# Fused attention and sparse-FFN kernel: feature-split schedule, causal masking of the score tiles, weight splitting on GpSimd, and the semaphores between attention and FFN

A Trainium2 kernel in raw Bass, reviewed for correctness before it was run.

## The reference

~~~python
import numpy as np
import jax
import jax.numpy as jnp
def _softmax(x, axis=-1):
    return jax.nn.softmax(x, axis=axis)
def _gelu(x):
    return jax.nn.gelu(x, approximate=True)
def _silu(x):
    return jax.nn.silu(x)
def _sigmoid(x):
    return jax.nn.sigmoid(x)
def _layernorm(x, axis=-1, eps=1e-05):
    m = jnp.mean(x, axis=axis, keepdims=True)
    v = jnp.var(x, axis=axis, keepdims=True)
    return (x - m) / jnp.sqrt(v + eps)
def _scatter_add(tgt, idx, src, axis=0):
    return tgt.at[idx].add(src)
def _segment_sum(src, seg, n):
    return jax.ops.segment_sum(src, seg, n)
kernel_name = 'mk_seq_postln_d1_jaxref_r8_01cee5'
def setup_inputs(seed: int=0):
    np.random.seed(seed)
    _w = jnp.asarray
    def _L0_attn_setup():
        import jax, jax.numpy as jnp
        import numpy as np
        H, NS = (16, 8)
        key = jax.random.key(seed)
        ks = jax.random.split(key, 8)
        B, S, Dm = (1, 256, 256)
        hd = Dm // H
        return {'hidden_states': jax.random.normal(ks[0], (B, S, Dm), jnp.float32), 'Wq': jax.random.normal(ks[1], (Dm, Dm), jnp.float32) * 0.02, 'Wk': jax.random.normal(ks[2], (Dm, Dm), jnp.float32) * 0.02, 'Wv': jax.random.normal(ks[3], (Dm, Dm), jnp.float32) * 0.02, 'Wo': jax.random.normal(ks[4], (Dm, Dm), jnp.float32) * 0.02, 'splat_positions': jax.random.normal(ks[5], (H, NS, hd), jnp.float32) * 0.02, 'splat_directions': jax.random.normal(ks[6], (H, NS, hd), jnp.float32) * 0.02, 'splat_log_scales': jnp.full((H, NS), np.float32(np.log(0.8)), jnp.float32), 'splat_log_amplitudes': jnp.full((H, NS), np.float32(-np.log(NS)), jnp.float32), 'directional_strength': jnp.float32(0.4), 'position_sensitivity': jnp.float32(0.3), 'gsa_strength': jnp.float32(-4.0)}
    _L0_attn_in = _L0_attn_setup()
    def _L0_ffn_setup():
        import jax, jax.numpy as jnp
        import numpy as np
        def _sparsify_2to4(h):
            B, S, I = h.shape
            g = h.reshape(B, S, I // 4, 4)
            a = jnp.abs(g)
            _, idx = jax.lax.top_k(a, 2)
            pos = jnp.arange(4)
            mask = (pos == idx[..., 0:1]) | (pos == idx[..., 1:2])
            return (g * mask.astype(g.dtype)).reshape(B, S, I)
        key = jax.random.key(seed)
        k1, k2, k3, k4 = jax.random.split(key, 4)
        B, S, H, I = (4, 256, 256, 1024)
        x = jax.random.normal(k1, (B, S, H), dtype=jnp.float32)
        w_gate = jax.random.normal(k2, (H, I), dtype=jnp.float32) / np.sqrt(H)
        w_up = jax.random.normal(k3, (H, I), dtype=jnp.float32) / np.sqrt(H)
        w_down = jax.random.normal(k4, (I, H), dtype=jnp.float32) / np.sqrt(I)
        return {'x': x, 'w_gate': w_gate, 'w_up': w_up, 'w_down': w_down}
    _L0_ffn_in = _L0_ffn_setup()
    _d = {'L0_attn_hidden_states': _L0_attn_in['hidden_states'], 'L0_attn_Wq': _L0_attn_in['Wq'], 'L0_attn_Wk': _L0_attn_in['Wk'], 'L0_attn_Wv': _L0_attn_in['Wv'], 'L0_attn_Wo': _L0_attn_in['Wo'], 'L0_attn_splat_positions': _L0_attn_in['splat_positions'], 'L0_attn_splat_directions': _L0_attn_in['splat_directions'], 'L0_attn_splat_log_scales': _L0_attn_in['splat_log_scales'], 'L0_attn_splat_log_amplitudes': _L0_attn_in['splat_log_amplitudes'], 'L0_attn_directional_strength': _L0_attn_in['directional_strength'], 'L0_attn_position_sensitivity': _L0_attn_in['position_sensitivity'], 'L0_attn_gsa_strength': _L0_attn_in['gsa_strength'], 'L0_ffn_w_gate': _L0_ffn_in['w_gate'], 'L0_ffn_w_up': _L0_ffn_in['w_up'], 'L0_ffn_w_down': _L0_ffn_in['w_down']}
    _x0 = _d['L0_attn_hidden_states']
    _d['L0_attn_hidden_states'] = jax.random.normal(jax.random.fold_in(jax.random.key(seed), 1), (1, 1024, 256), dtype=_x0.dtype)
    del _x0
    return _d
def reference(L0_attn_hidden_states, L0_attn_Wq, L0_attn_Wk, L0_attn_Wv, L0_attn_Wo, L0_attn_splat_positions, L0_attn_splat_directions, L0_attn_splat_log_scales, L0_attn_splat_log_amplitudes, L0_attn_directional_strength, L0_attn_position_sensitivity, L0_attn_gsa_strength, L0_ffn_w_gate, L0_ffn_w_up, L0_ffn_w_down):
    def _L0_attn_ref(hidden_states, Wq, Wk, Wv, Wo, splat_positions, splat_directions, splat_log_scales, splat_log_amplitudes, directional_strength, position_sensitivity, gsa_strength):
        import jax, jax.numpy as jnp
        import numpy as np
        H, NS = (16, 8)
        B, S, Dm = hidden_states.shape
        Hn, Ns, hd = splat_positions.shape
        def heads(x):
            return x.reshape(B, S, Hn, hd).transpose(0, 2, 1, 3)
        q = heads(hidden_states @ Wq.T)
        k = heads(hidden_states @ Wk.T)
        v = heads(hidden_states @ Wv.T)
        scores = jnp.einsum('bhid,bhjd->bhij', q, k) / jnp.sqrt(jnp.float32(hd))
        mask = jnp.tril(jnp.ones((S, S), bool))
        neg = jnp.finfo(scores.dtype).min
        def out_proj(attn):
            o = jnp.einsum('bhij,bhjd->bhid', attn, v)
            return o.transpose(0, 2, 1, 3).reshape(B, S, Dm) @ Wo.T
        std_out = out_proj(jax.nn.softmax(jnp.where(mask, scores, neg), axis=-1))
        scales = jnp.exp(splat_log_scales)
        amps = jnp.exp(splat_log_amplitudes)
        dirn = splat_directions / (jnp.linalg.norm(splat_directions, axis=-1, keepdims=True) + 1e-08)
        def splat_feats(x):
            diff = x[:, :, :, None, :] - splat_positions[None, :, None, :, :]
            gauss = jnp.exp(-0.5 * jnp.sum(diff * diff, -1) / (scales ** 2)[None, :, None, :])
            dirp = jnp.tanh(jnp.einsum('bhsnd,hnd->bhsn', diff, dirn))
            return (gauss, dirp)
        qg, qd = splat_feats(q)
        kg, kd = splat_feats(k)
        amp_b = amps[None, :, None, :]
        splat_attn = jnp.einsum('bhin,bhjn->bhij', amp_b * qg, kg) + directional_strength * jnp.einsum('bhin,bhjn->bhij', amp_b * qg * qd, kg * kd)
        gsa_scores = scores + position_sensitivity * splat_attn
        gsa_out = out_proj(jax.nn.softmax(jnp.where(mask, gsa_scores, neg), axis=-1))
        blend = jnp.minimum(jnp.float32(0.03), jax.nn.sigmoid(gsa_strength) * 0.15)
        return (1.0 - blend) * std_out + blend * gsa_out
    def _L0_ffn_ref(x, w_gate, w_up, w_down):
        import jax, jax.numpy as jnp
        import numpy as np
        def _sparsify_2to4(h):
            B, S, I = h.shape
            g = h.reshape(B, S, I // 4, 4)
            a = jnp.abs(g)
            _, idx = jax.lax.top_k(a, 2)
            pos = jnp.arange(4)
            mask = (pos == idx[..., 0:1]) | (pos == idx[..., 1:2])
            return (g * mask.astype(g.dtype)).reshape(B, S, I)
        h = jax.nn.silu(jnp.einsum('bsh,hi->bsi', x, w_gate)) * jnp.einsum('bsh,hi->bsi', x, w_up)
        h_sparse = _sparsify_2to4(h)
        return jnp.einsum('bsi,ih->bsh', h_sparse, w_down)
    x = L0_attn_hidden_states
    x = _layernorm(x + _L0_attn_ref(x, L0_attn_Wq, L0_attn_Wk, L0_attn_Wv, L0_attn_Wo, L0_attn_splat_positions, L0_attn_splat_directions, L0_attn_splat_log_scales, L0_attn_splat_log_amplitudes, L0_attn_directional_strength, L0_attn_position_sensitivity, L0_attn_gsa_strength), axis=-1)
    x = _layernorm(x + _L0_ffn_ref(x, L0_ffn_w_gate, L0_ffn_w_up, L0_ffn_w_down), axis=-1)
    return x
_drawn_inputs = setup_inputs
def setup_inputs(seed=0):
    import zlib
    import numpy as np
    out = dict(_drawn_inputs(seed))
    spreads = {'L0_attn_splat_log_scales': (-0.2231435477733612, 0.6),
     'L0_attn_splat_log_amplitudes': (-2.079441547393799, 0.6)}
    factors = {'L0_attn_Wq': 8.0,
     'L0_attn_Wk': 8.0,
     'L0_attn_Wv': 3.762,
     'L0_attn_Wo': 3.835,
     'L0_attn_splat_positions': 8.0,
     'L0_attn_splat_directions': 8.0}
    for name, (base, spread) in spreads.items():
        noise = np.random.default_rng([zlib.crc32(name.encode()), seed]).standard_normal(out[name].shape)
        drawn = base * np.exp(spread * noise) if base else spread * noise
        out[name] = jnp.asarray(drawn.astype(out[name].dtype))
    for name, factor in factors.items():
        out[name] = (out[name] * factor).astype(out[name].dtype)
    return out
~~~

## The kernel before

This version read memory that it had not written, or went out of bounds:

~~~text
RuntimeError: Attempt to read data for sbuf tensor feat_hik (id: 42) accessed memory that's uninitialized
~~~

Parts that the change does not touch are left out, as marked.

~~~python
from contextlib import ExitStack
import concourse.bass as bass
from concourse import mybir
F32 = mybir.dt.float32
F32R = mybir.dt.float32r
BF16 = mybir.dt.bfloat16
ALU = mybir.AluOpType
ACT = mybir.ActivationFunctionType
AX = mybir.AxisListType.X
P = 128
BANK = 512
EPS = 1e-5
MASKED = -1e30
def build_kernel(nc, X, WQ, WK, WV, WO, POS, DIR, LSC, LAM, DST, PSE, GSA, WG, WU, WD, OUT):
    _, S, D = X.shape
    H, NS, HD = POS.shape
    I = WG.shape[1]
    T = S // P
    KC = D // P
    PAIRS = H // KC
    HPC = H // KC
    G = S // BANK
    TPG = BANK // P
    SPL = 2 * NS
    assert KC == 2 and SPL == HD and HPC * HD == P and G == 2
    ROWS = 3 * (HD + SPL)
    MROW = ROWS
    SROWS = ROWS + 4
    NB = 3
    NP = 3
    SETS = I // (4 * P)
    HC = I // P
    SCALE = float(HD) ** -0.5
    steps = [(p, g, kt) for p in range(PAIRS) for g in range(G) for kt in range(TPG * (g + 1))]
    SPP = len(steps) // PAIRS
    masked_steps = [s for s, (p, g, kt) in enumerate(steps) if kt >= TPG * g]
    def q_offset(g, kt):
        return max(0, kt - TPG * g) * P
    def row_items(p):
        return [("max", p, hh, i, c) for hh in range(KC) for i in range(T) for c in range(i // TPG + 1)]
    per_pair = len(row_items(0))
    cost_t = [BANK - min(q_offset(g, kt), BANK // 2) for _, g, kt in steps]
    stream = [it for p in range(PAIRS) for it in row_items(p)]
    cost_m = [BANK if (i // TPG) > c or i % TPG == 3 else P * (i % TPG + 1) for _, _, _, i, c in stream]
    LEAD = 8
    before = stream[:per_pair] + [("turn_max", 0)] + stream[per_pair:per_pair + LEAD]
    at_step = [[] for _ in steps]
    sent = per_pair + LEAD
    total_t, total_m = float(sum(cost_t)), float(sum(cost_m))
# ... lines 50 to 74 left out
    with ExitStack() as ctx:
        def sem(name):
            return ctx.enter_context(nc.semaphore(name))
        def sb(name, shape, dt, own=ctx, **kw):
            return own.enter_context(nc.sbuf_tensor(name, shape, dt, **kw))
        ps = ctx.enter_context(nc.psum_tensor("ps", [P, 8, BANK], F32))
# ... lines 81 to 162 left out
        wins = sb("wins", [P, 4, BANK], BF16)
        x_loaded, w_loaded, spl_loaded = sem("x_loaded"), sem("w_loaded"), sem("spl_loaded")
        consts = sem("consts")
        ident_cast = sem("ident_cast")
        spl_act, spl_dve = sem("spl_act"), sem("spl_dve")
        spread, by_row = sem("spread"), sem("by_row")
        a_pe, a_act, a_dve = sem("a_pe"), sem("a_act"), sem("a_dve")
        lin_read = sem("lin_read")
        feat_f, feat_h, feat_l = sem("feat_f"), sem("feat_h"), sem("feat_l")
        v_done = sem("v_done")
        reused = sem("reused")
        st_loaded = [sem(f"st_loaded{b}") for b in range(NB)]
        m_loaded = sem("m_loaded")
        ring_full, ring_free = sem("ring_full"), sem("ring_free")
        rows_ready = sem("rows_ready")
        s_full, exp_done = sem("s_full"), sem("exp_done")
        mask_done, pv_done, o_evac = sem("mask_done"), sem("pv_done"), sem("o_evac")
        chain = sem("chain")
        raw_loaded = [sem(f"raw_loaded{n}") for n in range(3)]
        prep = sem("prep")
        f_pe, f_act, f_dve = sem("f_pe"), sem("f_act"), sem("f_dve")
        var_ready, std_ready, y_ready = sem("var_ready"), sem("std_ready"), sem("y_ready")
        gate_ready, hid_ready, mag_ready = sem("gate_ready"), sem("hid_ready"), sem("mag_ready")
        sparse_ready, sparse_hi, sparse_lo = sem("sparse_ready"), sem("sparse_hi"), sem("sparse_lo")
        out_ready, stored = sem("out_ready"), sem("stored")
        A_USES = ([("xt", b) for b in range(4)] + [("wt", 0), ("wt", 1), ("bt", 0), ("bt", 1)]
                  + [("proj", 0, hf, c) for hf in range(2) for c in range(2)] + [("wt", 2)]
                  + [(k, 0, hf, c) for hf in range(2) for c in range(2) for k in ("gauss", "dirp")]
                  + [("proj", 1, hf, c) for hf in range(2) for c in range(2)]
                  + [("v", 0), ("v", 1)]
                  + [(k, 1, hf, c) for hf in range(2) for c in range(2) for k in ("gauss", "dirp")]
                  + [("v", 2), ("v", 3), ("wt", 3)])
        A_READ = {"xt": "ad", "wt": "ad", "bt": "d", "proj": "ad", "gauss": "a", "dirp": "a", "v": "a"}
        F_USES = ([("at", b) for b in range(4)] + [("wo", b) for b in range(4)] + [("yt", b) for b in range(4)]
                  + [(k, 0, s, c) for s in range(SETS) for c in range(4) for k in ("gate", "up")]
                  + [(k, 1, 0, c) for c in range(4) for k in ("gate", "up")]
                  + [("down", 0), ("down", 1)]
                  + [(k, 1, s, c) for s in range(1, SETS) for c in range(4) for k in ("gate", "up")]
                  + [("down", 2), ("down", 3)])
        F_READ = {"at": "ad", "wo": "d", "yt": "ad", "gate": "a", "up": "d", "down": "d"}
        def counted(uses, read, who):
            out = [0]
            for u in uses:
                out.append(out[-1] + (who in read[u[0]]))
            return out
        A_ACT, A_DVE = counted(A_USES, A_READ, "a"), counted(A_USES, A_READ, "d")
        F_ACT, F_DVE = counted(F_USES, F_READ, "a"), counted(F_USES, F_READ, "d")
        a_index = {u: n for n, u in enumerate(A_USES)}
        f_index = {u: n for n, u in enumerate(F_USES)}
        def bank_free(pe, uses, read, acts, dves, act_sem, dve_sem, n):
            if n >= 8:
                if "a" in read[uses[n - 8][0]]:
                    pe.wait_ge(act_sem, acts[n - 7])
                if "d" in read[uses[n - 8][0]]:
                    pe.wait_ge(dve_sem, dves[n - 7])
        block = ctx.enter_context(nc.Block())
        @block.sync
        def _(sp):
            xv = X[0].rearrange("(t p) d -> p t d", p=P)
            sp.dma_start(x_sb[:, 0:4, :], xv[:, 0:4, :]).then_inc(x_loaded, 16)
            sp.dma_start(x_sb[:, 4:8, :], xv[:, 4:8, :]).then_inc(x_loaded, 16)
            def stack(p):
                b, r = p % NB, HD * p
                parts = ((q_st[b], base_hi[0], 0), (q_st[b], base_hi[0], 1), (q_st[b], base_lo[0], 2),
# ... lines 227 to 230 left out
                for dst, src, n in parts:
                    sp.dma_start(dst[HD * n:HD * n + HD, :, :].bitcast(F32),
                                 src[r:r + HD, :, :].bitcast(F32)).then_inc(st_loaded[b], 16)
            def maxima(p):
                sp.wait_ge(ring_free, ring_at[("turn_max", p)] + 1)
                b = p % NB
# ... lines 237 to 248 left out
            for p in range(PAIRS):
                if p + 1 < PAIRS:
                    maxima(p + 1)
                if p + 3 < PAIRS:
                    sp.wait_ge(s_full, 4 * SPP * (p + 1))
                    stack(p + 3)
                if p + 3 == PAIRS - 1:
                    for b in range(NB):
                        sp.wait_ge(st_loaded[b], 16 * 15 * len(range(b, PAIRS, NB)))
                    sp.dma_start(raw[0][:], WG.rearrange("(k p) i -> p k i", p=P)).then_inc(raw_loaded[0], 16)
                    sp.dma_start(raw[1][:], WU.rearrange("(k p) i -> p k i", p=P)).then_inc(raw_loaded[1], 16)
                    wd_next = True
            sp.wait_ge(prep, 8)
            sp.dma_start(raw[0][:], WD.rearrange("(s j c) n -> j s c n", s=SETS, c=4)).then_inc(raw_loaded[2], 16)
            ov = OUT[0].rearrange("(t p) d -> p t d", p=P)
            for t in range(T):
                sp.wait_ge(out_ready, t + 1)
                sp.dma_start(ov[:, t, :], x_sb[:, t, :]).then_inc(stored, 16)
            sp.wait_ge(stored, 16 * T)
        @block.gpsimd
        def _(pool):
            pool.memset(ident[:], 0.0).then_inc(consts, 1)
            pool.memset(causal[:], 0.0).then_inc(consts, 1)
            pool.wait_ge(consts, 2)
            pool.affine_select(out=ident[:], in_=ident[:], compare_op=ALU.not_equal, fill=1.0, base=0,
                               pattern=[[-1, P]], channel_multiplier=1).then_inc(consts, 1)
            pool.affine_select(out=causal[:], in_=causal[:], compare_op=ALU.is_ge, fill=MASKED, base=0,
                               pattern=[[-1, P]], channel_multiplier=1).then_inc(consts, 1)
            pool.memset(spread_rows[:], 0.0).then_inc(spread, 1)
            pool.wait_ge(spread, 1)
            for c in range(KC):
                pool.affine_select(out=spread_rows[:, c], in_=spread_rows[:, c], compare_op=ALU.not_equal, fill=1.0,
                                   base=-HPC * NS * c, pattern=[[-NS, HPC], [0, 2], [-1, NS]],
                                   channel_multiplier=1).then_inc(spread, 1)
            pool.memset(s_st[0][:].bitcast(F32), 0.0).then_inc(consts, 1)
            pool.wait_ge(consts, 5)
            pool.memset(k_st[0][ROWS:SROWS].bitcast(F32), 1.0).then_inc(consts, 1)
            pool.wait_ge(consts, 6)
            pool.memset(half[:], 1.0).then_inc(consts, 1)
            pool.wait_ge(consts, 7)
            pool.affine_select(out=half[:], in_=half[:], compare_op=ALU.is_ge, fill=0.0, base=-NS,
                               pattern=[[-HD, HPC]], channel_multiplier=1).then_inc(consts, 1)
            pool.wait_ge(consts, 8)
            pool.affine_select(out=half[:], in_=half[:], compare_op=ALU.is_ge, fill=0.0, base=HD - 1,
                               pattern=[[HD, HPC]], channel_multiplier=-1).then_inc(consts, 1)
            pool.memset(vx[:, :, :, HD:32], 1.0).then_inc(consts, 1)
            pool.wait_ge(spread, 4)
            blocks = xs.rearrange("p c j h d -> p (c j) h d")
            pool.affine_select(out=blocks, in_=blocks, compare_op=ALU.is_ge, fill=0.0, base=0,
                               pattern=[[0, 6], [-HD, HPC], [0, HD]], channel_multiplier=1).then_inc(spread, 1)
            pool.wait_ge(spread, 5)
            pool.affine_select(out=blocks, in_=blocks, compare_op=ALU.is_ge, fill=0.0, base=HD - 1,
                               pattern=[[0, 6], [HD, HPC], [0, HD]], channel_multiplier=-1).then_inc(spread, 1)
            for n in range(8):
                w, hf, c = n // 4, n // 2 % 2, n % 2
                cols = slice(hf * BANK, hf * BANK + BANK)
                pool.wait_ge(feat_h, n + 1)
                pool.tensor_tensor(feat_lo[w][:, c, cols], gauss[:, c, cols], feat_hi[w][:, c, cols].bitcast(F32),
                                   ALU.subtract).then_inc(feat_l, 1)
            pool.wait_ge(a_pe, len(A_USES))
            pool.wait_ge(a_act, A_ACT[-1])
            pool.wait_ge(a_dve, A_DVE[-1])
            pool.wait_ge(feat_l, 8)
            for b in range(1, NB):
                pool.memset(s_st[b][:].bitcast(F32), 0.0).then_inc(reused, 1)
                pool.wait_ge(reused, 2 * b - 1)
                pool.memset(k_st[b][ROWS:SROWS].bitcast(F32), 1.0).then_inc(reused, 1)
                pool.wait_ge(reused, 2 * b)
            def slices():
                for n, (src, hi, lo) in enumerate(((raw[0], wg_hi, wg_lo), (raw[1], wu_hi, wu_lo))):
                    rv = src[:].rearrange("p (k s j c) -> p k s c j", k=KC, s=SETS, c=4)
                    for k in range(KC):
                        for s in range(SETS):
                            yield n, rv[:, k, s], hi[:, k, s], lo[:, k, s]
                rv = raw[0][:].rearrange("p (m n) -> p m n", m=HC)
                for m in range(0, HC, 2):
                    yield 2, rv[:, m:m + 2], wd_hi[:, m:m + 2], wd_lo[:, m:m + 2]
            def split_weights():
                for n, src, hi, lo in slices():
                    pool.wait_ge(raw_loaded[n], 16)
                    pool.tensor_scalar(hi, src, 1.0, 0.0, ALU.mult, ALU.add).then_inc(prep, 1)
                    yield
                    done[0] += 1
                    pool.wait_ge(prep, done[0])
                    pool.tensor_tensor(lo, src, hi.bitcast(F32), ALU.subtract).then_inc(prep, 1)
                    done[0] += 1
                    yield
            done = [0]
            work = split_weights()
            for s, (p, g, kt) in enumerate(steps):
                if kt >= TPG * g:
                    pool.wait_ge(exp_done, 4 * s + 4)
                    off = q_offset(g, kt)
                    tile = pr[:, s % NP, :, off:off + P]
                    pool.affine_select(out=tile, in_=tile, compare_op=ALU.is_ge, fill=0.0, base=0,
                                       pattern=[[0, 4], [1, P]], channel_multiplier=-1).then_inc(mask_done, 1)
                if p >= 6:
                    if done[0] < 16:
                        next(work)
            for _ in work:
                pass
            for n in range(2):
                for s in range(SETS):
                    u = n * SETS + s
                    for c in range(4):
                        pool.wait_ge(sparse_hi, 4 * u + c + 1)
                        pool.tensor_tensor(ht_lo[:, 4 * s + c, :], hid[:, u % 2, c, :],
                                           ht_hi[:, 4 * s + c, :].bitcast(F32), ALU.subtract).then_inc(sparse_lo, 1)
        def magnitude(act, m):
            u, c = m // 4, m % 4
            act.wait_ge(hid_ready, m + 1)
            if c == 0 and u >= 1:
                act.wait_ge(sparse_ready, 4 * u)
            act.activation(mag[:, c, :], hid[:, u % 2, c, :], ACT.Abs).then_inc(mag_ready, 1)
        def highs(act, u):
            n, s = u // SETS, u % SETS
            if n >= 1 and s == 0:
                act.wait_ge(f_pe, f_index[("down", 1)] + 1)
            for c in range(4):
                act.wait_ge(sparse_ready, 4 * u + c + 1)
                act.activation(ht_hi[:, 4 * s + c, :], hid[:, u % 2, c, :], ACT.Copy).then_inc(sparse_hi, 1)
        @block.scalar
        def _(act):
# ... lines 372 to 387 left out
            for n, use in enumerate(A_USES):
# ... lines 389 to 407 left out
                elif kind in ("gauss", "dirp"):
                    _, w, hf, c = use
                    cols = slice(hf * BANK, hf * BANK + BANK)
                    if kind == "gauss":
                        act.wait_ge(spl_dve, 3)
                        if w == 1:
                            act.wait_ge(feat_l, n_feat - 4 + 1)
                        act.activation(gauss[:, c, cols], ps[:, bank, :], ACT.Exp,
                                       bias=spk[:, c, 6:7]).then_inc(a_act, 1)
                    else:
                        if w == 1:
                            act.wait_ge(feat_f, n_feat - 4 + 1)
                        act.activation(dirp[:, c, cols], ps[:, bank, :], ACT.Tanh,
                                       bias=spk[:, c, 7:8]).then_inc(a_act, 1)
                        n_feat += 1
                        if n_feat >= 2:
                            m = n_feat - 2
                            act.wait_ge(feat_f, m + 1)
                            mc = slice(m // 2 % 2 * BANK, (m // 2 % 2 + 1) * BANK)
                            act.activation(feat_hi[m // 4][:, m % 2, mc], gauss[:, m % 2, mc], ACT.Copy).then_inc(feat_h, 1)
                        if n_feat in (4, 8):
                            m = n_feat - 1
                            act.wait_ge(feat_f, m + 1)
                            mc = slice(m // 2 % 2 * BANK, (m // 2 % 2 + 1) * BANK)
                            act.activation(feat_hi[m // 4][:, m % 2, mc], gauss[:, m % 2, mc], ACT.Copy).then_inc(feat_h, 1)
                elif kind == "v":
                    t = 2 * use[1]
                    act.wait_ge(consts, 10)
                    act.activation(vx[:, t:t + 2, :, 0:HD],
                                   ps[:, bank, :].rearrange("p (t h d) -> p t h d", t=2, h=H), ACT.Copy).then_inc(a_act, 1)
            def evacuate(n):
                last = SPP * (n // G) + (TPG if n % G == 0 else SPP)
                act.wait_ge(pv_done, last)
                if n >= 2:
                    act.wait_ge(ring_full, ring_at[("turn_out", (n - 2) // G, n % G)] + 1)
                act.activation(o_sb[:, n % 2, :], ps[:, 7, :], ACT.Copy).then_inc(o_evac, 1)
            act.wait_ge(reused, 2 * (NB - 1))
            for s, (p, g, kt) in enumerate(steps):
                off = q_offset(g, kt)
                for t in range(4):
                    n = 4 * s + t
                    act.wait_ge(s_full, n + 1)
                    if s >= NP and t == 0:
                        act.wait_ge(pv_done, s - NP + 1)
                    act.activation(pr[:, s % NP, t, off:BANK], ps[:, 4 + n % 3, off:BANK], ACT.Exp).then_inc(exp_done, 1)
                if kt == 0 and s > 0:
                    evacuate(G * p + g - 1)
            evacuate(G * PAIRS - 1)
            n_std = 0
            for n, use in enumerate(F_USES):
                kind, bank = use[0], n % 8
                if kind == "yt" and n_std == 0:
                    for hf in range(2):
# ... lines 461 to 468 left out
                    b = use[1]
                    dst = at_hi if kind == "at" else yt_hi
                    act.activation(dst[:, :, 2 * P * b:2 * P * (b + 1)],
                                   ps[:, bank, :].rearrange("p (k t) -> p k t", k=KC), ACT.Copy).then_inc(f_act, 1)
                elif kind == "gate":
                    _, nn, s, c = use
                    u = nn * SETS + s
                    m = 4 * u + c
                    if m >= 2:
                        act.wait_ge(hid_ready, m - 1)
                    act.activation(sg[:, m % 2, :], ps[:, bank, :], ACT.Silu).then_inc(f_act, 1)
                    if m >= 1:
                        magnitude(act, m - 1)
                    if c == 2 and u >= 1:
                        highs(act, u - 1)
            magnitude(act, 8 * SETS - 1)
            highs(act, 2 * SETS - 1)
            for hf in range(2):
                act.wait_ge(var_ready, 3 + hf)
# ... lines 488 to 490 left out
        def _(pe):
            def three(out, lhs, rhs, first, last, **kw):
                pe.matmul(out, lhs[0], rhs[0], start=first, stop=False, **kw)
                pe.matmul(out, lhs[0], rhs[1], start=False, stop=False, **kw)
                return pe.matmul(out, lhs[1], rhs[0], start=False, stop=last, **kw)
            pe.wait_ge(consts, 4)
            for n, use in enumerate(A_USES):
                kind, bank = use[0], n % 8
                bank_free(pe, A_USES, A_READ, A_ACT, A_DVE, a_act, a_dve, n)
                if n == 4:
                    pe.wait_ge(spl_loaded, 16 * 7)
                    pe.wait_ge(spread, 3)
                    for c in range(KC):
                        mm = pe.matmul(ps[:, 7, c * (2 * HD + 2):(c + 1) * (2 * HD + 2)],
                                       spread_rows[:, c].rearrange("p h f n -> p (h f n)"), par[:], start=True, stop=True)
                    mm.then_inc(by_row, 1)
                if kind == "xt":
                    b = use[1]
# ... lines 509 to 545 left out
                elif kind == "v":
                    pe.wait_ge(a_dve, A_DVE[a_index[("wt", 2)] + 1])
                    for j in range(2):
                        t = 2 * use[1] + j
                        tok = slice(P * t, P * t + P)
                        for k in range(KC):
                            mm = three(ps[:, bank, j * D:(j + 1) * D], (xt_hi[:, k, tok], xt_lo[:, k, tok]),
                                       (w_hi[:, 2, k, :], w_lo[:, 2, k, :]), k == 0, k == KC - 1)
                mm.then_inc(a_pe, 1)
            pe.wait_ge(a_act, A_ACT[-1])
            pe.wait_ge(a_dve, A_DVE[-1])
            pe.wait_ge(ident_cast, 1)
            def item(it):
                r = ring_at[it]
                slot = 2 * (r % 2)
# ... lines 561 to 580 left out
                else:
                    _, p, g = it
                    n = G * p + g
                    pe.wait_ge(o_evac, n + 1)
                    for t in range(TPG):
                        mm = pe.transpose(ps[:, slot, t * P:(t + 1) * P], o_sb[:, n % 2, t * P:(t + 1) * P], ident[:])
                mm.then_inc(ring_full, 1)
            def values(s):
                p, g, kt = steps[s]
                off = q_offset(g, kt)
                pe.wait_ge(exp_done, 4 * s + 4)
                if s in masked_steps:
                    pe.wait_ge(mask_done, masked_steps.index(s) + 1)
                if kt == 0 and s > 0:
                    pe.wait_ge(o_evac, G * p + g)
                for t in range(4):
                    mm = pe.matmul(ps[32 * t:32 * t + 32, 7, off:BANK], vx[:, kt, p + HPC * (t // 2), :],
                                   pr[:, s % NP, t, off:BANK], start=(kt == 0), stop=(kt == TPG * (g + 1) - 1),
                                   skip_group_check=True)
                mm.then_inc(pv_done, 1)
            for it in before:
                item(it)
            for s, (p, g, kt) in enumerate(steps):
                b = p % NB
                if g == 0 and kt == 0:
                    pe.wait_ge(m_loaded, 32 * (p + 1))
                off = min(q_offset(g, kt), BANK // 2)
                mine = list(at_step[s])
                for t in range(4):
                    n = 4 * s + t
                    if n >= 3:
                        pe.wait_ge(exp_done, n - 2)
                    st = (s_st[b], q_st[b])[t % 2]
                    pe.matmul(ps[:, 4 + n % 3, off:BANK], k_st[b][0:SROWS, t // 2, kt * P:(kt + 1) * P],
                              st[0:SROWS, t // 2, g * BANK + off:(g + 1) * BANK],
                              start=True, stop=True).then_inc(s_full, 1)
                    if t % 2 == 1 and mine:
                        item(mine.pop(0))
                for it in mine:
                    item(it)
                if s >= 1:
                    values(s - 1)
            values(len(steps) - 1)
            for it in after:
                item(it)
            pe.wait_ge(exp_done, 4 * len(steps))
            pe.wait_ge(o_evac, G * PAIRS)
            pe.wait_ge(ring_free, len(ring))
            for n, use in enumerate(F_USES):
                kind, bank = use[0], n % 8
                bank_free(pe, F_USES, F_READ, F_ACT, F_DVE, f_act, f_dve, n)
                if kind in ("at", "yt"):
                    b = use[1]
                    src = attn if kind == "at" else y
                    if kind == "yt":
                        pe.wait_ge(y_ready, 2 * b + 2)
                    for k in range(KC):
                        for t in range(2):
                            o = (2 * k + t) * P
                            mm = pe.transpose(ps[:, bank, o:o + P], src[:, 2 * b + t, P * k:P * (k + 1)], ident[:])
                elif kind == "wo":
                    b = use[1]
                    pe.wait_ge(f_dve, F_DVE[f_index[("at", b)] + 1])
                    for j in range(2):
                        tok = slice(P * (2 * b + j), P * (2 * b + j + 1))
# ... lines 646 to 648 left out
                elif kind in ("gate", "up"):
                    _, nn, s, c = use
                    cols = slice(nn * BANK, nn * BANK + BANK)
                    pe.wait_ge(f_dve, F_DVE[f_index[("yt", 2 * nn + 1)] + 1])
                    if n == f_index[("gate", 0, 0, 0)]:
                        pe.wait_ge(prep, 24)
                    hi, lo = (wg_hi, wg_lo) if kind == "gate" else (wu_hi, wu_lo)
                    for k in range(KC):
                        mm = three(ps[:, bank, :], (hi[:, k, s, c], lo[:, k, s, c]),
                                   (yt_hi[:, k, cols], yt_lo[:, k, cols]), k == 0, k == KC - 1)
                else:
                    b = use[1]
                    pe.wait_ge(sparse_lo, 4 * SETS * (b // 2 + 1))
                    for j in range(2):
                        tok = slice(P * (2 * (b % 2) + j), P * (2 * (b % 2) + j + 1))
                        for m in range(HC):
                            mm = three(ps[:, bank, j * D:(j + 1) * D], (ht_hi[:, m, tok], ht_lo[:, m, tok]),
                                       (wd_hi[:, m, :], wd_lo[:, m, :]), m == 0, m == HC - 1)
                mm.then_inc(f_pe, 1)
        def sparsify(dve, link, u):
            h = hid[:, u % 2]
            dve.wait_ge(mag_ready, 4 * u + 4)
            dve.tensor_tensor(beats[:, 0:3, :], mag[:, 0:1, :].broadcast_to([P, 3, BANK]), mag[:, 1:4, :], ALU.is_ge)
            dve.tensor_tensor(beats[:, 3:5, :], mag[:, 1:2, :].broadcast_to([P, 2, BANK]), mag[:, 2:4, :], ALU.is_ge)
# ... lines 673 to 677 left out
            for c, (limit, op) in enumerate(((2.0, ALU.is_ge), (1.0, ALU.is_ge), (0.0, ALU.is_le), (1.0, ALU.is_le))):
                dve.scalar_tensor_tensor(out=h[:, c, :], in0=wins[:, c, :], scalar=limit, in1=h[:, c, :],
                                         op0=op, op1=ALU.mult).then_inc(sparse_ready, 1)
        @block.vector
        def _(dve):
            links = [0]
            def link(ins):
                links[0] += 1
                ins.then_inc(chain, 1)
                dve.wait_ge(chain, links[0])
            dve.wait_ge(consts, 4)
            dve.tensor_copy(ident_bf[:], ident[:]).then_inc(ident_cast, 1)
            dve.wait_ge(spl_loaded, 16 * 7)
            dve.wait_ge(by_row, 1)
# ... lines 692 to 696 left out
            dve.tensor_reduce(spk[:, :, 8:9], spsq[:, :, 0, :], AX, ALU.add)
            dve.tensor_reduce(spk[:, :, 4:5], spsq[:, :, 1, :], AX, ALU.add).then_inc(spl_dve, 1)
            link(dve.tensor_scalar(sc[:, 4:5], sc[:, 3:4], 1.0, None, ALU.add))
            link(dve.reciprocal(sc[:, 5:6], sc[:, 4:5]))
# ... lines 701 to 719 left out
            link(dve.tensor_reduce(spk[:, :, 4:5], spsq[:, :, 0, :], AX, ALU.add))
            dve.tensor_scalar(spk[:, :, 7:8], spk[:, :, 4:5], -1.0, None, ALU.mult).then_inc(spl_dve, 1)
            for c in range(KC):
                ins = dve.tensor_copy(xs[:, c], spt[:, c].unsqueeze(2).broadcast_to([P, 3, HPC, HD]))
            ins.then_inc(spread, 1)
            n_feat = 0
            for n, use in enumerate(A_USES):
# ... lines 727 to 731 left out
                if kind == "xt":
                    tok = slice(2 * P * use[1], 2 * P * (use[1] + 1))
                    dve.tensor_tensor(xt_lo[:, :, tok], ps[:, bank, :].rearrange("p (k t) -> p k t", k=KC),
                                      xt_hi[:, :, tok].bitcast(F32), ALU.subtract).then_inc(a_dve, 1)
                elif kind == "wt":
                    w = use[1]
                    hi, lo = (w_hi[:, w], w_lo[:, w]) if w < 3 else (wo_hi[:], wo_lo[:])
                    dve.tensor_tensor(lo, ps[:, bank, :].rearrange("p (k t) -> p k t", k=KC), hi.bitcast(F32),
                                      ALU.subtract).then_inc(a_dve, 1)
                elif kind == "bt":
                    dve.tensor_copy(bt[:, use[1]], ps[:, bank, 0:3 * P].rearrange("p (j f) -> p j f", j=3)).then_inc(a_dve, 1)
                elif kind == "proj":
# ... lines 744 to 748 left out
                    dve.scalar_tensor_tensor(out=base_lo[w][:, c, cols], in0=ps[:, bank, :],
                                             scalar=SCALE if w == 0 else 1.0, in1=base_hi[w][:, c, cols].bitcast(F32),
                                             op0=ALU.mult, op1=ALU.subtract).then_inc(a_dve, 1)
                elif kind == "dirp":
                    _, w, hf, c = use
# ... lines 754 to 757 left out
                    if w == 0:
                        dve.scalar_tensor_tensor(out=gauss[:, c, cols], in0=gauss[:, c, cols], scalar=spk[:, c, 12:13],
                                                 in1=dirp[:, c, cols], op0=ALU.mult, op1=ALU.mult).then_inc(feat_f, 1)
                    else:
                        dve.tensor_tensor(gauss[:, c, cols], gauss[:, c, cols], dirp[:, c, cols], ALU.mult).then_inc(feat_f, 1)
            for r, it in enumerate(ring):
                slot = 2 * (r % 2)
                if it[0] == "turn_max":
# ... lines 766 to 773 left out
                    link(dve.tensor_copy(mrow[:, :, 0].bitcast(F32R), mdiff[:]))
                    dve.tensor_tensor(mrow[:, :, 1].bitcast(F32R), mdiff[:], mrow[:, :, 0], ALU.subtract).then_inc(rows_ready, 1)
                dve.wait_ge(ring_full, r + 1)
                if it[0] == "max":
# ... lines 778 to 784 left out
                else:
                    _, p, g = it
                    sums_v = ps[:, slot, :].rearrange("p (a e) -> p a e", e=32)
                    link(dve.reciprocal(rec[:].unsqueeze(2), sums_v[:, :, HD:HD + 1]))
                    link(dve.tensor_tensor(rw[:], rec[:], blend[:].rearrange("p a v -> p (a v)"), ALU.mult))
                    dve.tensor_tensor(otmp[:].rearrange("p t h v d -> p (t h v) d"), sums_v[:, :, 0:HD],
                                      rw[:].unsqueeze(2).broadcast_to([P, 16, HD]), ALU.mult).then_inc(ring_free, 1)
                    dve.wait_ge(ring_free, r + 1)
                    dst = attn[:, TPG * g:TPG * (g + 1), :].rearrange("p t (h e) -> p t h e", h=KC)
                    dve.tensor_tensor(dst[:, :, :, HD * p:HD * (p + 1)], otmp[:, :, :, 0, :], otmp[:, :, :, 1, :],
                                      ALU.add).then_inc(v_done, 1)
            def variance(t, src):
                link(dve.bn_stats(stats[:, t, :], src[:, t, :]))
                link(dve.bn_aggr(mv[:, t, :], stats[:, t, :]))
            def add_eps(hf):
                dve.tensor_scalar(rstd[:, 4 * hf:4 * hf + 4, 0:1], mv[:, 4 * hf:4 * hf + 4, 1:2], EPS, None,
                                  ALU.add).then_inc(var_ready, 1)
            def normalize(hf, src, dst, count, done):
                dve.wait_ge(std_ready, count)
                link(dve.reciprocal(rstd[:, 4 * hf:4 * hf + 4, 2:3], rstd[:, 4 * hf:4 * hf + 4, 1:2]))
                for t in range(4 * hf, 4 * hf + 4):
                    dve.tensor_scalar(dst[:, t, :], src[:, t, :], mv[:, t, 0:1], rstd[:, t, 2:3],
                                      ALU.subtract, ALU.mult).then_inc(done, 1)
            for n, use in enumerate(F_USES):
                kind, bank = use[0], n % 8
# ... lines 810 to 817 left out
                if kind in ("at", "yt"):
                    tok = slice(2 * P * use[1], 2 * P * (use[1] + 1))
                    hi, lo = (at_hi, at_lo) if kind == "at" else (yt_hi, yt_lo)
                    dve.tensor_tensor(lo[:, :, tok], ps[:, bank, :].rearrange("p (k t) -> p k t", k=KC),
                                      hi[:, :, tok].bitcast(F32), ALU.subtract).then_inc(f_dve, 1)
                elif kind == "wo":
                    t = 2 * use[1]
                    dve.tensor_tensor(y[:, t:t + 2, :], ps[:, bank, :].rearrange("p (t d) -> p t d", t=2),
                                      x_sb[:, t:t + 2, :], ALU.add).then_inc(f_dve, 1)
                    dve.wait_ge(f_dve, F_DVE[n + 1])
                    variance(t, y)
                    variance(t + 1, y)
                    if use[1] % 2 == 1:
                        add_eps(use[1] // 2)
                elif kind == "up":
                    _, nn, s, c = use
                    u = nn * SETS + s
                    dve.wait_ge(f_act, F_ACT[n])
                    if u >= 2 and c == 0:
                        dve.wait_ge(sparse_lo, 4 * (u - 1))
                    dve.tensor_tensor(hid[:, u % 2, c, :], ps[:, bank, :], sg[:, (4 * u + c) % 2, :],
                                      ALU.mult).then_inc(f_dve, 1)
                    dve.wait_ge(f_dve, F_DVE[n + 1])
                    dve.engine_nop().then_inc(hid_ready, 1)
                    if c == 3:
                        sparsify(dve, link, u)
                else:
                    t = 2 * use[1]
                    dve.tensor_tensor(x_sb[:, t:t + 2, :], ps[:, bank, :].rearrange("p (t d) -> p t d", t=2),
                                      y[:, t:t + 2, :], ALU.add).then_inc(f_dve, 1)
                    dve.wait_ge(f_dve, F_DVE[n + 1])
                    variance(t, x_sb)
                    variance(t + 1, x_sb)
# ... lines 851 to 854 left out
_INS = ["L0_attn_hidden_states", "L0_attn_Wq", "L0_attn_Wk", "L0_attn_Wv", "L0_attn_Wo",
# ... lines 856 to 858 left out
def kernel(**inputs):
# ... lines 860 to 865 left out
    for name in _INS:
# ... lines 867 to 870 left out
        args.append(nc.dram_tensor(f"in_{name}_dram", a.shape, _mybir.dt.from_np(a.dtype), kind="ExternalInput").ap())
    out = nc.dram_tensor("out_0_dram", (1, 1024, 256), _mybir.dt.float32, kind="ExternalOutput").ap()
# ... lines 873 to 876 left out
~~~

## The change

The revision makes the high-part copies of the eight splat-feature tiles run exactly once each, so that `feat_h` counts match the tiles that GpSimd reads. Causal masking moves from a GpSimd select on the exponentials to a second PE matmul that adds `causal` to the diagonal block of the scores before the exponential. GpSimd is then free to split the FFN weights as soon as they are loaded. ACT now waits on `f_dve` directly for the hidden tiles, and PE waits for the finished attention rows through `attn_done`.

~~~diff
--- before.py
+++ after.py
@@ -32,9 +32,8 @@
     HC = I // P
     SCALE = float(HD) ** -0.5
     steps = [(p, g, kt) for p in range(PAIRS) for g in range(G) for kt in range(TPG * (g + 1))]
     SPP = len(steps) // PAIRS
-    masked_steps = [s for s, (p, g, kt) in enumerate(steps) if kt >= TPG * g]
     def q_offset(g, kt):
         return max(0, kt - TPG * g) * P
     def row_items(p):
         return [("max", p, hh, i, c) for hh in range(KC) for i in range(T) for c in range(i // TPG + 1)]
@@ -168,22 +167,22 @@
         spread, by_row = sem("spread"), sem("by_row")
         a_pe, a_act, a_dve = sem("a_pe"), sem("a_act"), sem("a_dve")
         lin_read = sem("lin_read")
         feat_f, feat_h, feat_l = sem("feat_f"), sem("feat_h"), sem("feat_l")
-        v_done = sem("v_done")
+        attn_done = sem("attn_done")
         reused = sem("reused")
         st_loaded = [sem(f"st_loaded{b}") for b in range(NB)]
         m_loaded = sem("m_loaded")
         ring_full, ring_free = sem("ring_full"), sem("ring_free")
         rows_ready = sem("rows_ready")
         s_full, exp_done = sem("s_full"), sem("exp_done")
-        mask_done, pv_done, o_evac = sem("mask_done"), sem("pv_done"), sem("o_evac")
+        pattn_done, o_evac = sem("pattn_done"), sem("o_evac")
         chain = sem("chain")
         raw_loaded = [sem(f"raw_loaded{n}") for n in range(3)]
         prep = sem("prep")
         f_pe, f_act, f_dve = sem("f_pe"), sem("f_act"), sem("f_dve")
         var_ready, std_ready, y_ready = sem("var_ready"), sem("std_ready"), sem("y_ready")
-        gate_ready, hid_ready, mag_ready = sem("gate_ready"), sem("hid_ready"), sem("mag_ready")
+        mag_ready = sem("mag_ready")
         sparse_ready, sparse_hi, sparse_lo = sem("sparse_ready"), sem("sparse_hi"), sem("sparse_lo")
         out_ready, stored = sem("out_ready"), sem("stored")
         A_USES = ([("xt", b) for b in range(4)] + [("wt", 0), ("wt", 1), ("bt", 0), ("bt", 1)]
                   + [("proj", 0, hf, c) for hf in range(2) for c in range(2)] + [("wt", 2)]
@@ -208,8 +207,10 @@
         A_ACT, A_DVE = counted(A_USES, A_READ, "a"), counted(A_USES, A_READ, "d")
         F_ACT, F_DVE = counted(F_USES, F_READ, "a"), counted(F_USES, F_READ, "d")
         a_index = {u: n for n, u in enumerate(A_USES)}
         f_index = {u: n for n, u in enumerate(F_USES)}
+        def hidden_count(m):
+            return F_DVE[f_index[("up", m // (4 * SETS), m // 4 % SETS, m % 4)] + 1]
         def bank_free(pe, uses, read, acts, dves, act_sem, dve_sem, n):
             if n >= 8:
                 if "a" in read[uses[n - 8][0]]:
                     pe.wait_ge(act_sem, acts[n - 7])
@@ -256,9 +257,8 @@
                     for b in range(NB):
                         sp.wait_ge(st_loaded[b], 16 * 15 * len(range(b, PAIRS, NB)))
                     sp.dma_start(raw[0][:], WG.rearrange("(k p) i -> p k i", p=P)).then_inc(raw_loaded[0], 16)
                     sp.dma_start(raw[1][:], WU.rearrange("(k p) i -> p k i", p=P)).then_inc(raw_loaded[1], 16)
-                    wd_next = True
             sp.wait_ge(prep, 8)
             sp.dma_start(raw[0][:], WD.rearrange("(s j c) n -> j s c n", s=SETS, c=4)).then_inc(raw_loaded[2], 16)
             ov = OUT[0].rearrange("(t p) d -> p t d", p=P)
             for t in range(T):
@@ -322,32 +322,13 @@
                             yield n, rv[:, k, s], hi[:, k, s], lo[:, k, s]
                 rv = raw[0][:].rearrange("p (m n) -> p m n", m=HC)
                 for m in range(0, HC, 2):
                     yield 2, rv[:, m:m + 2], wd_hi[:, m:m + 2], wd_lo[:, m:m + 2]
-            def split_weights():
-                for n, src, hi, lo in slices():
-                    pool.wait_ge(raw_loaded[n], 16)
-                    pool.tensor_scalar(hi, src, 1.0, 0.0, ALU.mult, ALU.add).then_inc(prep, 1)
-                    yield
-                    done[0] += 1
-                    pool.wait_ge(prep, done[0])
-                    pool.tensor_tensor(lo, src, hi.bitcast(F32), ALU.subtract).then_inc(prep, 1)
-                    done[0] += 1
-                    yield
-            done = [0]
-            work = split_weights()
-            for s, (p, g, kt) in enumerate(steps):
-                if kt >= TPG * g:
-                    pool.wait_ge(exp_done, 4 * s + 4)
-                    off = q_offset(g, kt)
-                    tile = pr[:, s % NP, :, off:off + P]
-                    pool.affine_select(out=tile, in_=tile, compare_op=ALU.is_ge, fill=0.0, base=0,
-                                       pattern=[[0, 4], [1, P]], channel_multiplier=-1).then_inc(mask_done, 1)
-                if p >= 6:
-                    if done[0] < 16:
-                        next(work)
-            for _ in work:
-                pass
+            for m, (n, src, hi, lo) in enumerate(slices()):
+                pool.wait_ge(raw_loaded[n], 16)
+                pool.tensor_scalar(hi, src, 1.0, 0.0, ALU.mult, ALU.add).then_inc(prep, 1)
+                pool.wait_ge(prep, 2 * m + 1)
+                pool.tensor_tensor(lo, src, hi.bitcast(F32), ALU.subtract).then_inc(prep, 1)
             for n in range(2):
                 for s in range(SETS):
                     u = n * SETS + s
                     for c in range(4):
@@ -355,9 +336,9 @@
                         pool.tensor_tensor(ht_lo[:, 4 * s + c, :], hid[:, u % 2, c, :],
                                            ht_hi[:, 4 * s + c, :].bitcast(F32), ALU.subtract).then_inc(sparse_lo, 1)
         def magnitude(act, m):
             u, c = m // 4, m % 4
-            act.wait_ge(hid_ready, m + 1)
+            act.wait_ge(f_dve, hidden_count(m))
             if c == 0 and u >= 1:
                 act.wait_ge(sparse_ready, 4 * u)
             act.activation(mag[:, c, :], hid[:, u % 2, c, :], ACT.Abs).then_inc(mag_ready, 1)
         def highs(act, u):
@@ -419,9 +400,9 @@
                             act.wait_ge(feat_f, n_feat - 4 + 1)
                         act.activation(dirp[:, c, cols], ps[:, bank, :], ACT.Tanh,
                                        bias=spk[:, c, 7:8]).then_inc(a_act, 1)
                         n_feat += 1
-                        if n_feat >= 2:
+                        if n_feat % 4 != 1:
                             m = n_feat - 2
                             act.wait_ge(feat_f, m + 1)
                             mc = slice(m // 2 % 2 * BANK, (m // 2 % 2 + 1) * BANK)
                             act.activation(feat_hi[m // 4][:, m % 2, mc], gauss[:, m % 2, mc], ACT.Copy).then_inc(feat_h, 1)
@@ -436,9 +417,9 @@
                     act.activation(vx[:, t:t + 2, :, 0:HD],
                                    ps[:, bank, :].rearrange("p (t h d) -> p t h d", t=2, h=H), ACT.Copy).then_inc(a_act, 1)
             def evacuate(n):
                 last = SPP * (n // G) + (TPG if n % G == 0 else SPP)
-                act.wait_ge(pv_done, last)
+                act.wait_ge(pattn_done, last)
                 if n >= 2:
                     act.wait_ge(ring_full, ring_at[("turn_out", (n - 2) // G, n % G)] + 1)
                 act.activation(o_sb[:, n % 2, :], ps[:, 7, :], ACT.Copy).then_inc(o_evac, 1)
             act.wait_ge(reused, 2 * (NB - 1))
@@ -447,9 +428,9 @@
                 for t in range(4):
                     n = 4 * s + t
                     act.wait_ge(s_full, n + 1)
                     if s >= NP and t == 0:
-                        act.wait_ge(pv_done, s - NP + 1)
+                        act.wait_ge(pattn_done, s - NP + 1)
                     act.activation(pr[:, s % NP, t, off:BANK], ps[:, 4 + n % 3, off:BANK], ACT.Exp).then_inc(exp_done, 1)
                 if kt == 0 and s > 0:
                     evacuate(G * p + g - 1)
             evacuate(G * PAIRS - 1)
@@ -474,9 +455,9 @@
                     _, nn, s, c = use
                     u = nn * SETS + s
                     m = 4 * u + c
                     if m >= 2:
-                        act.wait_ge(hid_ready, m - 1)
+                        act.wait_ge(f_dve, hidden_count(m - 2))
                     act.activation(sg[:, m % 2, :], ps[:, bank, :], ACT.Silu).then_inc(f_act, 1)
                     if m >= 1:
                         magnitude(act, m - 1)
                     if c == 2 and u >= 1:
@@ -588,17 +569,15 @@
             def values(s):
                 p, g, kt = steps[s]
                 off = q_offset(g, kt)
                 pe.wait_ge(exp_done, 4 * s + 4)
-                if s in masked_steps:
-                    pe.wait_ge(mask_done, masked_steps.index(s) + 1)
                 if kt == 0 and s > 0:
                     pe.wait_ge(o_evac, G * p + g)
                 for t in range(4):
                     mm = pe.matmul(ps[32 * t:32 * t + 32, 7, off:BANK], vx[:, kt, p + HPC * (t // 2), :],
                                    pr[:, s % NP, t, off:BANK], start=(kt == 0), stop=(kt == TPG * (g + 1) - 1),
                                    skip_group_check=True)
-                mm.then_inc(pv_done, 1)
+                mm.then_inc(pattn_done, 1)
             for it in before:
                 item(it)
             for s, (p, g, kt) in enumerate(steps):
                 b = p % NB
@@ -610,11 +589,15 @@
                     n = 4 * s + t
                     if n >= 3:
                         pe.wait_ge(exp_done, n - 2)
                     st = (s_st[b], q_st[b])[t % 2]
-                    pe.matmul(ps[:, 4 + n % 3, off:BANK], k_st[b][0:SROWS, t // 2, kt * P:(kt + 1) * P],
-                              st[0:SROWS, t // 2, g * BANK + off:(g + 1) * BANK],
-                              start=True, stop=True).then_inc(s_full, 1)
+                    mm = pe.matmul(ps[:, 4 + n % 3, off:BANK], k_st[b][0:SROWS, t // 2, kt * P:(kt + 1) * P],
+                                   st[0:SROWS, t // 2, g * BANK + off:(g + 1) * BANK], start=True, stop=True)
+                    if kt >= TPG * g:
+                        diagonal = q_offset(g, kt)
+                        mm = pe.matmul(ps[:, 4 + n % 3, diagonal:diagonal + P], causal[:], ident_bf[:],
+                                       start=False, stop=True, skip_group_check=True)
+                    mm.then_inc(s_full, 1)
                     if t % 2 == 1 and mine:
                         item(mine.pop(0))
                 for it in mine:
                     item(it)
@@ -625,8 +608,9 @@
                 item(it)
             pe.wait_ge(exp_done, 4 * len(steps))
             pe.wait_ge(o_evac, G * PAIRS)
             pe.wait_ge(ring_free, len(ring))
+            pe.wait_ge(attn_done, G * PAIRS)
             for n, use in enumerate(F_USES):
                 kind, bank = use[0], n % 8
                 bank_free(pe, F_USES, F_READ, F_ACT, F_DVE, f_act, f_dve, n)
                 if kind in ("at", "yt"):
@@ -791,9 +775,9 @@
                                       rw[:].unsqueeze(2).broadcast_to([P, 16, HD]), ALU.mult).then_inc(ring_free, 1)
                     dve.wait_ge(ring_free, r + 1)
                     dst = attn[:, TPG * g:TPG * (g + 1), :].rearrange("p t (h e) -> p t h e", h=KC)
                     dve.tensor_tensor(dst[:, :, :, HD * p:HD * (p + 1)], otmp[:, :, :, 0, :], otmp[:, :, :, 1, :],
-                                      ALU.add).then_inc(v_done, 1)
+                                      ALU.add).then_inc(attn_done, 1)
             def variance(t, src):
                 link(dve.bn_stats(stats[:, t, :], src[:, t, :]))
                 link(dve.bn_aggr(mv[:, t, :], stats[:, t, :]))
             def add_eps(hf):
@@ -836,10 +820,8 @@
                     if u >= 2 and c == 0:
                         dve.wait_ge(sparse_lo, 4 * (u - 1))
                     dve.tensor_tensor(hid[:, u % 2, c, :], ps[:, bank, :], sg[:, (4 * u + c) % 2, :],
                                       ALU.mult).then_inc(f_dve, 1)
-                    dve.wait_ge(f_dve, F_DVE[n + 1])
-                    dve.engine_nop().then_inc(hid_ready, 1)
                     if c == 3:
                         sparsify(dve, link, u)
                 else:
                     t = 2 * use[1]
~~~

## The check

The check is the build for the chip, then a run in the instruction-level simulator with its race detector on. The run must end, and the outputs must be finite and agree with the reference within bounds. The ways it can end:

A. it passes
B. a data race: two accesses to the same memory (SBUF, PSUM or DRAM) that nothing orders, a PSUM bank conflict among them
C. a semaphore race: a wait that different increments can meet, or an increment or clear that is not ordered with a wait and can change what the wait sees
D. deadlock or hang: instructions wait on each other for ever, whether the build finds the cycle, the simulator stops, or the run times out
E. NaN or inf turns up in an output or on the way
F. wrong values: finite, but they differ from the reference by more than the check allows
G. a read of memory that was never written or still holds another tile's data, or an access out of bounds
H. the build refuses the kernel: no space, an operand or instruction that the hardware rules do not allow, or a check of the builder such as low-precision accumulation
I. the chip stops the program with an error

## The review, before the run

**Feature copies.** The old test `n_feat >= 2` copied tile 3 twice, at `n_feat` 4 and 5, so `feat_h` ran one ahead of the second half. With `n_feat % 4 != 1` the copies are m=0 at 2, m=1 at 3, m=2 and 3 at 4, none at 5, m=4 at 6, m=5 at 7, and m=6 and 7 at 8. That makes eight increments in order, and GpSimd's `wait_ge(feat_h, n + 1)` names the right tile. The indices (`m // 4`, `m // 2 % 2`, `m % 2`) agree on both sides. Reuse of `gauss` waits on `feat_l` and reuse of `dirp` waits on `feat_f`, from 1 to 4. No cycle found.

**Mask matmul.** `causal[p, j]` is 0 for p >= j and -1e30 otherwise. As stationary operand against the identity it yields `causal[query, key]` at [key, query], the layout of the score tile, so keys after the query are masked.
- `diagonal` is 0, 128, 256 or 384. The first matmul starts at `min(q_offset, 256)`, so the mask always lands on columns just written with `start=True`. The Trainium skill's PSUM page says that a matmul without the first flag adds where the bit is set, and that the stop flag has no effect.
- The products are 0 or -1e30 and never infinite, so no NaN arises, and the exponential gives 0.
- `causal` is ready at `consts` 4 and `ident_bf` at `ident_cast` 1; PE waits for both.
- The declaration of `causal` is hidden. A bf16 identity made only for PE suggests that it is bf16 too.

**Score semaphores and banks.** `s_full` rises once per t, on the last matmul, so 4 per step still holds for ACT and for SP's `4 * SPP * (p + 1)`. Banks 4 to 6 are guarded by `exp_done, n - 2`. `pr` is written by ACT and read by PE after `exp_done 4s+4`; its slot is reused after `pattn_done s-NP+1`. GpSimd no longer touches it, so dropping `mask_done` is sound.

**Weight split.** There are 4+4+4 slices with two increments each, 24 in total, matching PE's `prep, 24`. `prep` 8 is the last read of WG in `raw[0]`, before WD overwrites it. Each low part waits for `2 * m + 1`.
- GpSimd no longer waits on attention steps before writing `wg_hi` through `wd_lo`. The raw loads follow SP's waits on every `st_loaded`, so overlap with the base and feature tiles is ordered.
- WD used to be split after the last `exp_done`. If `wd_hi` or `wd_lo` shared bytes with the q/k stacks, this would now race.
- Two raw tiles and six split tiles are about 64 KiB per partition, matching base plus features by estimate. That makes stack overlap unlikely, but the allocations are hidden.

**Hidden tiles.** `hidden_count(m)` decodes m into (nn, s, c) correctly. Each DVE-read use raises `f_dve` once, in order, including the two `down` uses between m=11 and m=12.
- `sg` reuse waits for m-2.
- Without DVE's own wait, `sparsify` is still ordered after the `hid` writes: DVE raises `f_dve`, ACT's `magnitude` waits for it, and DVE waits for `mag_ready 4u+4`.
- Around `down` 0 and 1, `sparse_lo` 8 comes from `highs(1)` at m=10, before PE needs it. `sparsify(2)` needs `magnitude(11)`, which follows gate 12, and from DVE gate 12 needs only `hidden_count(10)`. No deadlock.

**Attention rows.** `ring_free` rises before the last `attn` write, so it never covered that write. `attn_done` rises once per `turn_out`, 16 in all, and PE waits for `G * PAIRS` = 16.

**Other checks.** `evacuate` waits for values(s-1), which PE issues in step s. The 2:4 thresholds match top-2 with ties going to the lower index. No visible use of a removed semaphore remains.

**Least trust.** The earlier start of the weight split over reused SBUF deserves the least trust. Next are the row-maximum and ring sections, hidden here and later than the point where the previous run stopped.

A 60%, B 14%, C 3%, D 5%, E 2%, F 7%, G 5%, H 3%, I 1%.

Forecast: A.

## The result

The version passed the check.

## Why

**Feature copies.** The earlier run stopped at a read of `feat_hik` that nobody had written, and the counts explain it.
- Under `n_feat >= 2`, ACT copied m=0 at 2, m=1 at 3, m=2 and m=3 at 4, and m=3 again at 5.
- `feat_h` was therefore 5 while `feat_hi[1]` was still empty. GpSimd's wait for n=4, `pool.wait_ge(feat_h, n + 1)`, was met by the repeat.
- `n_feat % 4 != 1` leaves eight copies, so the fifth increment is the copy of m=4. This run got past that place.

**Mask matmul.** The score matmul has `start=True`, and the mask matmul has `start=False` on columns the first has just written. `diagonal` is 0, 128, 256 or 384, and the score starts at most at 256.
- The Trainium skill's PSUM page says such a matmul adds where the bit is set. A second `start=True` would have overwritten the diagonal scores.
- `causal` as stationary operand against the identity gives `causal[query, key]` at [key, query]. Swapped operands would have masked the wrong triangle.
- `mm.then_inc(s_full, 1)` stands on the last matmul of each t. On the first, ACT could read the bank while PE was still adding. On both, four per step would become eight on the diagonal steps.

**GpSimd outside the attention loop.** No attention instruction shown now waits on a GpSimd mask; `values` waits on `exp_done` and, at kt=0 after the first step, on `o_evac`. This matters because GpSimd may now block on `raw_loaded`. SP issues those loads only after `s_full` reaches 240 (p=4, 4 * 12 * 5). Had `mask_done` stayed, with the masks after the split loop, PE and GpSimd would have waited for each other.

**Weight split.** There are 12 slices with two increments each, 24 in all, which is PE's `pe.wait_ge(prep, 24)`. The first four slices read WG, so `prep` 8 frees `raw[0]` for WD. A smaller number there could have let WD land on WG still being read. The raw loads follow SP's waits on every `st_loaded`, so the split follows the last stack copy.

**Hidden tiles.** `f_dve` counts every DVE-read use. `hidden_count(0)` is 13, `hidden_count(11)` is 24 and `hidden_count(12)` is 27, because `down` 0 and 1 come between. A plain 13 + m would give 25 at m=12, which `down` 0 already satisfies, so ACT could read `hid` too early. `sparsify` stays behind the writes of `hid` through ACT's wait and `mag_ready`.

**Attention rows.** `ring_free` rises before the last add into `attn`. The rename shows that `v_done` was only created and incremented, so nothing waited on it. `pe.wait_ge(attn_done, G * PAIRS)` asks for 16, one per `turn_out`. The earlier run stopped at the feature read, so whether the old gap would have been reported is not run.

**Not settled.** The SBUF placement of `raw` and the split weights, the dtype of `causal`, and the row-maximum code are left out. The pass says they hold, but not by which lines. No run removes one of these waits alone, so apart from the repeated copy of the earlier run every slip named here is not run.

## On a chip

The Trainium skill's ScalarE page reports `exp` off by up to 165 ULP. By the code, the 2:4 selection compares magnitudes, so a near tie could choose another element on a chip; a chip run is not shown.

## The review in hindsight

The forecast was right. The deciding step was listing the copies by `n_feat` instead of trusting the new condition: it explained the earlier error ("`feat_h` ran one ahead of the second half") and showed eight increments in order. It also counted `f_dve` across the two `down` uses, where a count by m alone would have gone wrong, and saw that `ring_free` "never covered that write" of `attn`.

One real flaw remains. "The 2:4 thresholds match top-2 with ties going to the lower index" is listed as checked, but the lines that form `wins` are left out. Only the first comparisons and the final limits can be read, so it should have been marked as a guess.

The race that the review named, the weight split over reused SBUF, rested on the hidden allocations and was marked as such. The line that would order a base and feature overlap, SP's wait on `st_loaded` before the raw loads, was found. For a possible stack overlap only a size estimate was offered.

## What to carry to other kernels

When a loop signals one tile late, list the increments by trip across the seam between groups. One repeated copy can satisfy the next group's first wait, and the reader can then read a tile nobody has written. When a dedicated semaphore is replaced by a shared counter, recount where other uses fall between. When a second matmul joins an accumulation, keep the first flag on the first matmul only and signal from the last.
